# A change to a kernel

A Trainium2 kernel in raw Bass. Each change is traced through the code before it is run; then its result is given, and at the end why.

## The inputs

From the reference program:

~~~python
kernel_name = 'mk_adj_ffn_d1_adj_r2_c61a5a'
~~~

The reference program's inputs, by name, type and shape:

~~~text
x: float32 [8, 1024, 128]
adj: int32 [8, 1024, 1024]
L0_gnn_W: float32 [128, 128]
L0_gnn_a: float32 [1, 256]
L0_ffn_Wr: float32 [128, 8]
L0_ffn_br: float32 [8]
L0_ffn_W1: float32 [8, 128, 128]
L0_ffn_b1: float32 [8, 128]
L0_ffn_g1: float32 [8, 128]
L0_ffn_be1: float32 [8, 128]
L0_ffn_m1: float32 [8, 128]
L0_ffn_v1: float32 [8, 128]
L0_ffn_W2: float32 [8, 128, 128]
L0_ffn_b2: float32 [8, 128]
L0_ffn_g2: float32 [8, 128]
L0_ffn_be2: float32 [8, 128]
L0_ffn_m2: float32 [8, 128]
L0_ffn_v2: float32 [8, 128]
L0_ffn_Wo: float32 [8, 128, 128]
L0_ffn_bo: float32 [8, 128]
~~~

## The kernel

This version passes the check below. Parts that the changes do not touch are left out, as marked.

~~~python
from contextlib import ExitStack
import concourse.bass as bass
from concourse import mybir
P = 128
F32 = mybir.dt.float32
F32R = mybir.dt.float32r
BF16 = mybir.dt.bfloat16
I32 = mybir.dt.int32
ALU = mybir.AluOpType
ACT = mybir.ActivationFunctionType
AX_X = mybir.AxisListType.X
LN_EPS = 1e-5
BN_EPS = 1e-3
SLOPE = 0.2
MASKED = 1e30
LAG = 3
def gat_moe(nc, x, adj, gnn_W, gnn_a, Wr, br, W1, b1, g1, be1, m1, v1, W2, b2, g2, be2, m2, v2, Wo, bo, out):
    B, N, D = x.shape
    E, _, H = W1.shape
    U = N // P
    NT = N // P
    assert B == 8 and U == 8 and E == 8 and D == P and H == P
    TOK = B * P
    HALF = TOK // 2
# ... lines 25 to 27 left out
    with ctx:
        def sb(name, shape, dt=F32):
            return ctx.enter_context(nc.sbuf_tensor(name, shape, dt))
        def sem(name):
            return ctx.enter_context(nc.semaphore(name))
        ident = sb("ident", [P, P])
        minus_half = sb("minus_half", [P, 2 * E])
        big = sb("big", [P, 1])
        neg_r = sb("neg_r", [P, B, N])
        neg_r02 = sb("neg_r02", [P, B, N])
        neg_l08 = sb("neg_l08", [P, B * U])
        h_all = sb("h_all", [P, B, NT, D])
        adj_t = sb("adj_t", [P, 2, N], I32)
        x_t = sb("x_t", [P, 4, D])
        mask = sb("mask", [P, N], BF16)
        score = sb("score", [P, N])
        probs = sb("probs", [P, N])
        probsT = sb("probsT", [P, NT, P])
        row_min = sb("row_min", [P, 2])
        row_sum = sb("row_sum", [P, 2])
        row_rcp = sb("row_rcp", [P, 2])
        x1 = sb("x1", [P, 3 * TOK])
        stats = sb("stats", [P, 6])
        pro_stats = sb("pro_stats", [P, NT, 6])
        pro_mv = sb("pro_mv", [P, 2, NT, 2])
        pro_var = sb("pro_var", [P, 2, NT])
        pro_rstd = sb("pro_rstd", [P, NT])
        mean_var = sb("mean_var", [P, B, 2])
        var_eps = sb("var_eps", [P, B])
        rstd = sb("rstd", [P, B])
        xn_y = sb("xn_y", [P, TOK])
        xT_hi = sb("xT_hi", [P, TOK], F32R)
        xT_lo = sb("xT_lo", [P, TOK], F32R)
        hidden = sb("hidden", [P, 2, TOK])
        a1, a2 = hidden[:, 0], hidden[:, 1]
        a1_hi = sb("a1_hi", [P, TOK], F32R)
        a1_lo = sb("a1_lo", [P, TOK], F32R)
        a2_hi = sb("a2_hi", [P, TOK], F32R)
        a2_lo = sb("a2_lo", [P, TOK], F32R)
# ... lines 67 to 69 left out
        W2_hi = sb("W2_hi", [P, E * H], F32R)
        W2_lo = sb("W2_lo", [P, E * H], F32R)
# ... lines 72 to 97 left out
        yc_T = sb("yc_T", [P, P])
        pro_x = hidden
        pro_xn = xn_y
        pro_xnT = x1[:, TOK:2 * TOK]
        s2_b = xn_y[:]
        W1_raw = x1[:, 2 * TOK:3 * TOK]
        Wo_raw = h_all[:, B - 1]
        W2_raw = route_b[:].rearrange("p e h -> p (e h)")
        bank = ctx.enter_context(nc.psum_tensor("bank", [P, 8, 512], F32))
        za = bank[:, 0:2, :].rearrange("p a n -> p (a n)")
        zb = bank[:, 2:4, :].rearrange("p a n -> p (a n)")
        yb = bank[:, 4:6, :].rearrange("p a n -> p (a n)")
# ... lines 110 to 112 left out
        adj_loaded = [sem(f"adj_loaded{i}") for i in range(2)]
# ... lines 114 to 119 left out
        consts = sem("consts")
# ... lines 121 to 130 left out
        s2_ready = sem("s2_ready")
        W1_hi_ready = sem("W1_hi_ready")
        W2_scaled = sem("W2_scaled")
        W2_hi_ready = sem("W2_hi_ready")
        Wo_hi_ready = sem("Wo_hi_ready")
        W1_lo_ready = sem("W1_lo_ready")
        W2_lo_ready = sem("W2_lo_ready")
        Wo_lo_ready = sem("Wo_lo_ready")
        yc_psum = sem("yc_psum")
        yc_ready = sem("yc_ready")
        pst = sem("pst")
        pag = sem("pag")
        pve = sem("pve")
        prs = sem("prs")
        pxn = sem("pxn")
        pT = sem("pT")
        pTc = sem("pTc")
        ph = sem("ph")
        phc = sem("phc")
        pl = sem("pl")
        pr = sem("pr")
        prc = sem("prc")
        pr02 = sem("pr02")
        mask_ready = sem("mask_ready")
        e_ready = sem("e_ready")
        score_ready = sem("score_ready")
# ... lines 157 to 165 left out
        rstd_ready = sem("rstd_ready")
        xn_ready = sem("xn_ready")
# ... lines 168 to 185 left out
        yc2_ready = sem("yc2_ready")
        y_ready = sem("y_ready")
# ... lines 188 to 195 left out
        hi2_ready = sem("hi2_ready")
        lo2_ready = sem("lo2_ready")
        z3_done = sem("z3_done")
        def runs(first, last, v):
            return not isinstance(v, int) or first <= v <= last
        def turn(u, s, lag):
            return (u - 1, s - lag) if s >= lag else (u - 2, s - lag + E)
        def early(u, s):
            return isinstance(u, int) and u == 1 and s < LAG
        def await_turns(eng, semaphore, value):
            if not isinstance(value, int) or value > 0:
                eng.wait_ge(semaphore, value)
        def over_groups(eng, body, last):
            body(1)
            with eng.Fori(2, U) as u:
                body(u)
            for u in range(U, last + 1):
                body(u)
        block = ctx.enter_context(nc.Block())
        @block.sync
        def _(sp):
            def load_tile(u, s, wait):
                n = 8 * u + s
                if wait:
                    sp.wait_ge(mask_ready, n - 1)
                sp.dma_start(adj_t[:, s % 2, :], adj[s, bass.ds(u * P, P), :]).then_inc(adj_loaded[s % 2], 16)
                if not isinstance(n, int) or n >= 4:
                    sp.wait_ge(x1_ready, n - 3)
                sp.dma_start(x_t[:, s % 4, :], x[s, bass.ds(u * P, P), :]).then_inc(xt_loaded[s % 4], 16)
            def load_batch(b):
                if b >= 2:
                    sp.wait_ge(pxn, b - 1)
                sp.dma_start(pro_x[:, b % 2, :].rearrange("p (t d) -> p t d", d=D), x_tiles[b]).then_inc(
                    prox_loaded[b % 2], 16)
            load_batch(0)
            sp.sem_inc(stored, 16)
            sp.dma_start(W_sb[:], gnn_W).then_inc(gnn_loaded, 16)
            sp.dma_start(a_cols[:], gnn_a.rearrange("o (c p) -> p (o c)", c=2), allow_slow_non_contiguous=True).then_inc(gnn_loaded, 16)
            load_batch(1)
            for s in range(2):
                load_tile(0, s, False)
            sp.wait_ge(rows_clear, 1)
            for i, v in enumerate((v1, v2, g1, g2, b1, b2, m1, m2, be1, be2)):
                sp.dma_start(prm_rows[i * E:(i + 1) * E, :], v).then_inc(prm_loaded, 16)
            sp.dma_start(W1_raw.rearrange("p (e h) -> p e h", e=E), W1.rearrange("e d h -> d e h")).then_inc(w_loaded, 16)
            sp.dma_start(route_b[:], W2.rearrange("e d h -> d e h")).then_inc(w_loaded, 16)
            sp.dma_start(Wo_raw, Wo.rearrange("e h d -> h e d")).then_inc(w_loaded, 16)
            sp.dma_start(Wr_sb[:], Wr).then_inc(w_loaded, 16)
            sp.dma_start(br_b[:], br.partition_broadcast(P)).then_inc(w_loaded, 16)
            sp.dma_start(bo_sb[:], bo).then_inc(w_loaded, 16)
            for b in range(2, B):
                load_batch(b)
                load_tile(0, b, True)
            def store(g):
                sp.wait_ge(out_ready, g + 1)
                slot = x1[:, bass.ds((g % 3) * TOK, TOK)].rearrange("p (b d) -> p b d", b=B)
                sp.dma_start(out_groups[g] if isinstance(g, int) else
                             out_groups[bass.ds(g, 1)].rearrange("t p b d -> (t p) b d"), slot).then_inc(stored, 16)
            for s in range(8):
                load_tile(1, s, True)
            with sp.Fori(2, U) as u:
                for s in range(8):
                    load_tile(u, s, True)
                store(u - 2)
            store(U - 2)
            store(U - 1)
            sp.wait_ge(stored, 16 * (U + 1))
        @block.gpsimd
        def _(pool):
            nc.gpsimd.memset(ident[:], 0.0).then_inc(consts, 1)
            nc.gpsimd.memset(minus_half[:], -0.5).then_inc(consts, 1)
            nc.gpsimd.memset(big[:], MASKED).then_inc(consts, 1)
            nc.gpsimd.memset(prm_rows[:], 0.0).then_inc(rows_clear, 1)
            nc.gpsimd.memset(t2_diag[:], 0.0).then_inc(consts, 1)
            pool.wait_ge(consts, 4)
            nc.gpsimd.affine_select(out=ident[:], in_=ident[:], compare_op=ALU.not_equal, fill=1.0, base=0,
                                    pattern=[[-1, P]], channel_multiplier=1).then_inc(ident_ready, 1)
            tt = nc.gpsimd.tensor_tensor
            def score_table(b):
                pool.wait_ge(prc, b + 1)
                nc.gpsimd.tensor_scalar(neg_r02[:, b], neg_r[:, b], SLOPE, 1.0, ALU.mult, ALU.mult).then_inc(pr02, 1)
            def batch_normalise(b):
                pool.wait_ge(pve, b + 1)
                if b >= 1:
                    pool.wait_ge(pxn, b)
                tt(pro_rstd[:], pro_var[:, b % 2], minus_half[:, 0:NT], ALU.pow).then_inc(prs, 1)
                pool.wait_ge(prs, b + 1)
                if b >= 1:
                    pool.wait_ge(pT, 2 * b)
                for t in range(NT):
                    last = nc.gpsimd.tensor_scalar(pro_xn[:, t * D:(t + 1) * D], pro_x[:, b % 2, t * D:(t + 1) * D],
                                                   pro_mv[:, b % 2, t, 0:1], pro_rstd[:, t:t + 1], ALU.subtract, ALU.mult)
                last.then_inc(pxn, 1)
            batch_normalise(0)
            batch_normalise(1)
            score_table(0)
            batch_normalise(2)
            score_table(1)
            pair = [prm[:, 2 * E * i:2 * E * (i + 1)] for i in range(5)]
            pool.wait_ge(prm_ready, 1)
            nc.gpsimd.tensor_scalar(bn_t[:], pair[0], BN_EPS, None, ALU.add).then_inc(bn_step, 1)
            pool.wait_ge(bn_step, 1)
            tt(bn_s[:], bn_t[:], minus_half[:], ALU.pow).then_inc(bn_step, 1)
            pool.wait_ge(bn_step, 2)
            tt(bn_s[:], bn_s[:], pair[1], ALU.mult).then_inc(bn_step, 1)
            tt(bn_t[:], pair[2], pair[3], ALU.subtract).then_inc(bn_step, 1)
            pool.wait_ge(bn_step, 4)
            tt(bn_t[:], bn_t[:], bn_s[:], ALU.mult).then_inc(bn_step, 1)
            pool.wait_ge(bn_step, 5)
            tt(bn_t[:], bn_t[:], pair[4], ALU.add).then_inc(bn_step, 1)
            pool.wait_ge(bn_step, 6)
            nc.gpsimd.tensor_scalar(neg_t2[:], bn_t[:, E:2 * E], -1.0, None, ALU.mult).then_inc(bn_step, 1)
            nc.gpsimd.tensor_copy(t2_diag[:, 0:E * E:E + 1], bn_t[:, E:2 * E]).then_inc(bn_step, 1)
            for b in range(3, B):
                batch_normalise(b)
                score_table(b - 1)
                if b == 5:
                    pool.wait_ge(Wo_hi_ready, 1)
                    tt(Wo_lo[:], Wo_raw.rearrange("p e d -> p (e d)"), Wo_hi[:].bitcast(F32), ALU.subtract).then_inc(Wo_lo_ready, 1)
                if b == 6:
                    pool.wait_ge(W1_hi_ready, 1)
                    tt(W1_lo[:], W1_raw, W1_hi[:].bitcast(F32), ALU.subtract).then_inc(W1_lo_ready, 1)
            score_table(B - 1)
            pool.wait_ge(s2_ready, 1)
            tt(W2_raw, W2_raw, s2_b, ALU.mult).then_inc(W2_scaled, 1)
            pool.wait_ge(W2_hi_ready, 1)
            tt(W2_lo[:], W2_raw, W2_hi[:].bitcast(F32), ALU.subtract).then_inc(W2_lo_ready, 1)
            def group_rstd(g):
                pool.wait_ge(var_ready, g + 1)
                await_turns(pool, xn_ready, g)
                nc.gpsimd.tensor_tensor(rstd[:], var_eps[:], minus_half[:, 0:B], ALU.pow).then_inc(rstd_ready, 1)
            def group_sum(g):
                pool.wait_ge(xn_ready, g + 1)
                await_turns(pool, meanT_psum, g)
                tt(node_sum[:], xn_y[:, 0:TOK // 2], xn_y[:, TOK // 2:TOK], ALU.add).then_inc(sum_step, 1)
                pool.wait_ge(sum_step, 3 * g + 1)
                tt(node_sum[:, 0:TOK // 4], node_sum[:, 0:TOK // 4], node_sum[:, TOK // 4:TOK // 2], ALU.add).then_inc(sum_step, 1)
                pool.wait_ge(sum_step, 3 * g + 2)
                tt(node_sum[:, 0:P], node_sum[:, 0:P], node_sum[:, P:2 * P], ALU.add).then_inc(sum_step, 1)
            def iteration(u):
                for s in range(8):
                    if s == 1 and runs(0, U - 1, u - 1):
                        group_rstd(u - 1)
                    if s == 2 and runs(0, U - 1, u - 1):
                        group_sum(u - 1)
                    ge, e = turn(u, s, LAG + 1)
                    if runs(0, U - 1, ge):
                        pool.wait_ge(hi2_ready, E * ge + e + 1)
                        tt(a2_lo[:], a2, a2_hi[:].bitcast(F32), ALU.subtract).then_inc(lo2_ready, 1)
            over_groups(pool, iteration, U + 1)
        @block.scalar
        def _(act):
            def relu1(u, s):
                g, e = turn(u, s, LAG)
                if not runs(0, U - 1, g):
                    return
                k = E * g + e
                act.wait_ge(z1_ready, k + 1)
                await_turns(act, lo1_ready, k)
                nc.scalar.activation(a1, za, ACT.Relu, bias=bn_t[:, e:e + 1], scale=bn_s[:, e:e + 1]).then_inc(a1_ready, 1)
            def hi1(u, s):
                g, e = turn(u, s, LAG)
                if not runs(0, U - 1, g):
                    return
                k = E * g + e
                act.wait_ge(a1_ready, k + 1)
                await_turns(act, z2_ready, k)
                nc.scalar.activation(a1_hi[:], a1, ACT.Copy).then_inc(hi1_ready, 1)
            def hi2(u, s):
                g, e = turn(u, s, LAG + 1)
                if not runs(0, U - 1, g):
                    return
                k = E * g + e
                act.wait_ge(a2_ready, k + 1)
                await_turns(act, z3_done, k)
                nc.scalar.activation(a2_hi[:], a2, ACT.Copy).then_inc(hi2_ready, 1)
            def copy_pT(u, s, half):
                b = (s - 1) % 8
                m = 8 * u + s - 1
                if not runs(0, 8 * U - 1, m):
                    return
                act.wait_ge(pt_psum, 2 * m + half + 1)
                if half == 0:
                    await_turns(act, o_ready, m)
                nc.scalar.activation(probsT[:, 4 * half:4 * half + 4].rearrange("p t i -> p (t i)"), ptb, ACT.Copy).then_inc(pt_copied, 1)
            def add_edges(u, s):
                if not runs(0, U - 1, u):
                    return
                n = 8 * u + s
                act.wait_ge(adj_loaded[s % 2], 16 * (4 * u + s // 2 + 1))
                await_turns(act, score_ready, n)
                nc.scalar.activation(mask[:], adj_t[:, s % 2, :], ACT.Relu, bias=big[:, 0:1], scale=-MASKED).then_inc(mask_ready, 1)
            def exponentials(u, s):
                if not runs(0, U - 1, u):
                    return
                n = 8 * u + s
                act.wait_ge(score_ready, n + 1)
                await_turns(act, pt_psum, 2 * n)
                nc.scalar.activation(probs[:], score[:], ACT.Exp, bias=row_min[:, s % 2:s % 2 + 1], scale=-1.0,
                                     accum_out=row_sum[:, s % 2:s % 2 + 1]).then_inc(p_ready, 1)
            def step(u, s):
                    n = 8 * u + s
                    g = u - 1
                    if s == LAG + 1 and runs(0, U - 1, g):
                        act.wait_ge(rb_psum, g + 1)
                        await_turns(act, a2_ready, 8 * g)
                        nc.scalar.activation(route_b[:].rearrange("p e f -> p (e f)"), zb, ACT.Copy).then_inc(rb_ready, 1)
                    copy_pT(u, s, 0)
                    if early(u, s):
                        copy_pT(u, s, 1)
                    add_edges(u, s)
                    relu1(u, s)
                    if s == LAG and runs(0, U - 1, g):
                        act.wait_ge(meanT_psum, g + 1)
                        nc.scalar.activation(meanT[:], ob[:, 0:P], ACT.Copy).then_inc(meanT_ready, 1)
                    if not early(u, s):
                        copy_pT(u, s, 1)
                    hi1(u, s)
                    if s == LAG - 1 and runs(0, U - 1, g):
                        act.wait_ge(xT_psum, g + 1)
                        nc.scalar.activation(xT_hi[:], za, ACT.Copy).then_inc(xhi_ready, 1)
                    if s == LAG and runs(0, U - 1, g):
                        act.wait_ge(loff_ready, g + 1)
                        nc.scalar.activation(route_e[:], logit_off[:], ACT.Exp, accum_out=route_sum[:]).then_inc(re_ready, 1)
                    exponentials(u, s)
                    hi2(u, s)
            for b in range(B + 1):
                if b >= 1:
                    copy_pT(0, b - 1, 0)
                for i in range(2 if b < B else 0):
                    act.wait_ge(pT, 2 * b + i + 1)
                    if b >= 1 and i == 0:
                        act.wait_ge(ph, b)
                    half = slice(i * HALF, (i + 1) * HALF)
                    nc.scalar.activation(pro_xnT[:, half], za[:, half], ACT.Copy).then_inc(pTc, 1)
                if b == B:
                    act.wait_ge(s2_psum, 1)
                    nc.scalar.activation(s2_b, za, ACT.Copy).then_inc(s2_ready, 1)
                if b >= 1:
                    if b == 1:
                        act.wait_ge(consts, 4)
                    add_edges(0, b - 1)
                    copy_pT(0, b - 1, 1)
                if b < B:
                    act.wait_ge(pl, 2 * b + 2)
                    if b == B - 1:
                        act.wait_ge(Wo_lo_ready, 1)
                    nc.scalar.activation(h_all[:, b], pro_h[:, :, 0:D], ACT.Copy).then_inc(phc, 1)
                if b == 5:
                    act.wait_ge(yc_psum, 1)
                    nc.scalar.activation(y_const[:], bank[0:E, 0, 0:D], ACT.Copy).then_inc(yc_ready, 1)
                if b >= 1:
                    exponentials(0, b - 1)
                if b < B:
                    act.wait_ge(pr, b + 1)
                    nc.scalar.activation(neg_r[:, b], za, ACT.Copy).then_inc(prc, 1)
                if b == 1:
                    act.wait_ge(prm_psum, 1)
                    nc.scalar.activation(prm[:], bank[:, 6, 0:10 * E], ACT.Copy).then_inc(prm_ready, 1)
                if b == 4:
                    act.wait_ge(w_loaded, 16 * 6)
                    nc.scalar.activation(Wo_hi[:], Wo_raw.rearrange("p e d -> p (e d)"), ACT.Copy).then_inc(Wo_hi_ready, 1)
                if b == 5:
                    nc.scalar.activation(W1_hi[:], W1_raw, ACT.Copy).then_inc(W1_hi_ready, 1)
            def iteration(u):
                for s in range(8):
                    if u is not None and not (isinstance(u, int) and u > U and s > 5):
                        step(u, s)
                    if isinstance(u, int) and u == 1 and s == 0:
                        act.wait_ge(W2_scaled, 1)
                        nc.scalar.activation(W2_hi[:], W2_raw, ACT.Copy).then_inc(W2_hi_ready, 1)
            over_groups(act, iteration, U + 1)
        @block.vector
        def _(dve):
# ... lines 470 to 474 left out
            def batch(b):
                return pro_x[:, b % 2, :].rearrange("p (t d) -> p t d", d=D)
            def batch_stats(b):
                dve.wait_ge(prox_loaded[b % 2], 16 * (b // 2 + 1))
                for t in range(NT):
                    last = v.bn_stats(pro_stats[:, t, :], batch(b)[:, t, :])
                last.then_inc(pst, 1)
                dve.wait_ge(pst, b + 1)
                if b >= 2:
                    dve.wait_ge(pxn, b - 1)
                for t in range(NT):
                    last = v.bn_aggr(pro_mv[:, b % 2, t, :], pro_stats[:, t, :])
                last.then_inc(pag, 1)
                dve.wait_ge(pag, b + 1)
                v.tensor_scalar(pro_var[:, b % 2], pro_mv[:, b % 2, :, 1], LN_EPS, None, ALU.add).then_inc(pve, 1)
            def batch_scores(b):
                dve.wait_ge(ph, b + 1)
                v.tensor_scalar(neg_r_col[:], pro_h[:, :, D + 1], -1.0, None, ALU.mult).then_inc(pl, 1)
                v.tensor_scalar(neg_l08[:, b * U:(b + 1) * U], pro_h[:, :, D], -(1.0 - SLOPE), None, ALU.mult).then_inc(pl, 1)
            def x1_tile(um, b):
                return x1[:, bass.ds((um % 3) * TOK + b * D, D)]
            def gate2(u, s):
# ... lines 497 to 500 left out
                dve.wait_ge(z2_ready, k + 1)
                await_turns(dve, lo2_ready, k)
                if e == 0:
                    dve.wait_ge(rb_ready, ge + 1)
                v.scalar_tensor_tensor(a2.rearrange("p (b f) -> p b f", b=B),
                                       zb.rearrange("p (b f) -> p b f", b=B), neg_t2[:, e:e + 1],
                                       route_b[:, e:e + 1, :].to_broadcast([P, B, P]),
                                       ALU.max, ALU.mult).then_inc(a2_ready, 1)
            def step(u, s):
                    g = u - 1
# ... lines 511 to 516 left out
                    if old:
# ... lines 518 to 522 left out
                        v.scalar_tensor_tensor(x1_tile(um, b2_), ob[:, 0:D], row_rcp[:, c:c + 1], x_t[:, b2_ % 4, :],
                                               ALU.mult, ALU.add).then_inc(x1_ready, 1)
                    if old:
                        dve.wait_ge(x1_ready, m2_ + 1)
                        await_turns(dve, mv_ready, m2_)
                        if b2_ == 0:
                            await_turns(dve, xn_ready, um)
                    if live:
                        await_turns(dve, p_ready, n)
                        v.scalar_tensor_tensor(score[:], neg_r[:, s], neg_l08[:, bass.ds(s * U + u, 1)], neg_r02[:, s],
                                               ALU.add, ALU.min).then_inc(e_ready, 1)
                    if old:
                        v.bn_stats(stats[:], x1_tile(um, b2_)).then_inc(stats_ready, 1)
                        dve.wait_ge(stats_ready, m2_ + 1)
                    if live:
                        dve.wait_ge(e_ready, n + 1)
                        dve.wait_ge(mask_ready, n + 1)
                    m = n - 1
                    if runs(0, 8 * U - 1, m):
                        dve.wait_ge(p_ready, m + 1)
                        v.reciprocal(row_rcp[:, 1 - c:2 - c], row_sum[:, 1 - c:2 - c]).then_inc(rcp_ready, 1)
                    if old:
                        v.bn_aggr(mean_var[:, b2_, :], stats[:]).then_inc(mv_ready, 1)
                    if live:
                        v.tensor_tensor_reduce(score[:], score[:], mask[:], 1.0, 3e38, ALU.add, ALU.min,
                                               row_min[:, c:c + 1]).then_inc(score_ready, 1)
                    if s == 1 and runs(0, U - 1, g):
                        dve.wait_ge(mv_ready, 8 * g + 8)
                        v.tensor_scalar(var_eps[:], mean_var[:, :, 1], LN_EPS, None, ALU.add).then_inc(var_ready, 1)
                    if s == LAG and runs(0, U - 1, g):
                        dve.wait_ge(lg_psum, g + 1)
                        await_turns(dve, loff_ready, g)
                        v.scalar_tensor_tensor(logits[:], za[:, 0:E], 1.0 / B, br_b[:], ALU.mult, ALU.add).then_inc(lg_ready, 1)
                    if s == LAG and runs(0, U - 1, g):
                        dve.wait_ge(lg_ready, g + 1)
                        v.reduce_max(logit_max[:], logits[:], AX_X).then_inc(lmax_ready, 1)
                        dve.wait_ge(lmax_ready, g + 1)
                        v.tensor_scalar(logit_off[:], logits[:], logit_max[:], None, ALU.subtract).then_inc(loff_ready, 1)
                    gate2(u, s)
                    if s == LAG and runs(0, U - 1, g):
                        dve.wait_ge(re_ready, g + 1)
                        await_turns(dve, route_ready, g)
                        v.reciprocal(route_rcp[:], route_sum[:]).then_inc(rr_ready, 1)
                        dve.wait_ge(rr_ready, g + 1)
                        v.tensor_scalar(route[:], route_e[:], route_rcp[:], None, ALU.mult).then_inc(route_ready, 1)
                    ge, e = turn(u, s, LAG)
                    if runs(0, U - 1, ge):
                        k = E * ge + e
                        dve.wait_ge(hi1_ready, k + 1)
                        v.tensor_tensor(a1_lo[:], a1, a1_hi[:].bitcast(F32), ALU.subtract).then_inc(lo1_ready, 1)
                    if s == LAG - 1 and runs(0, U - 1, g):
                        dve.wait_ge(xhi_ready, g + 1)
                        v.tensor_tensor(xT_lo[:], za, xT_hi[:].bitcast(F32), ALU.subtract).then_inc(xlo_ready, 1)
                    if s == LAG + 2 and runs(0, U - 1, u - 2):
                        dve.wait_ge(yT_psum, u - 1)
                        slot = x1[:, bass.ds(((u - 2) % 3) * TOK, TOK)]
                        v.tensor_tensor(slot, slot, za, ALU.add).then_inc(out_ready, 1)
                    if s == LAG + 3 and runs(0, U - 1, g):
                        dve.wait_ge(rT_psum, g + 1)
                        v.tensor_copy(routeT[:], za[0:E, 0:P]).then_inc(rT_ready, 1)
                    if s == LAG + 4 and runs(0, U - 1, g):
                        dve.wait_ge(yc2_psum, g + 1)
                        await_turns(dve, y_ready, g)
                        v.tensor_copy(yc_T[:], za[:, 0:P]).then_inc(yc2_ready, 1)
                    if s == LAG - 2 and runs(0, U - 1, g):
                        dve.wait_ge(rstd_ready, g + 1)
                        for b in range(B):
                            last = v.tensor_scalar(xn_y[:, b * D:(b + 1) * D], x1_tile(g, b), mean_var[:, b, 0:1],
                                                   rstd[:, b:b + 1], ALU.subtract, ALU.mult)
                        last.then_inc(xn_ready, 1)
                    if s == LAG + 1 and runs(0, U - 1, u - 2):
                        dve.wait_ge(z3_done, 8 * (u - 1))
                        dve.wait_ge(yc2_ready, u - 1)
                        v.tensor_tensor(xn_y[:].rearrange("p (b f) -> p b f", b=B), yb.rearrange("p (b f) -> p b f", b=B),
                                        yc_T[:].unsqueeze(1).to_broadcast([P, B, P]), ALU.add).then_inc(y_ready, 1)
            batch_stats(0)
            batch_stats(1)
            for b in range(B + 1):
                if b >= 1:
                    dve.wait_ge(pr02, b)
                    step(0, b - 1)
                if b < B:
                    batch_scores(b)
                if b + 2 < B:
                    batch_stats(b + 2)
            dve.wait_ge(pxn, B)
            def iteration(u):
                for s in range(8):
                    if not (isinstance(u, int) and u > U and s > 5):
                        step(u, s)
            over_groups(dve, iteration, U + 1)
        @block.tensor
        def _(pe):
# ... lines 616 to 620 left out
            def three(z, w_hi, w_lo, a_hi, a_lo, clear=True, close=True):
                for w, a, first, final in ((w_hi, a_hi, clear, False), (w_hi, a_lo, False, False), (w_lo, a_hi, False, close)):
                    for i in range(2):
                        last = mm(z[:, i * HALF:(i + 1) * HALF], w, a[:, i * HALF:(i + 1) * HALF], start=first, stop=final)
                return last
            def transpose_group(src, done):
                for b in range(B):
                    last = nc.tensor.transpose(za[:, b * P:(b + 1) * P], src[:, b * P:(b + 1) * P], ident[:])
                last.then_inc(done, 1)
            def layer1(u, s):
                g, e = turn(u, s, LAG)
# ... lines 632 to 642 left out
                if s == 0 and runs(0, U - 1, u - 2):
                    pe.wait_ge(yc2_ready, u - 1)
                await_turns(pe, a1_ready, k)
                w = slice(e * H, (e + 1) * H)
                three(za, W1_hi[:, w], W1_lo[:, w], xT_hi[:], xT_lo[:]).then_inc(z1_ready, 1)
                return k
            def transpose_probs(u, s, half):
                m = 8 * u + s - 1
                if not runs(0, 8 * U - 1, m):
                    return
                if half == 0:
                    pe.wait_ge(p_ready, m + 1)
                await_turns(pe, pt_copied, 2 * m + half)
                for t in range(4):
                    q = 4 * half + t
                    last = nc.tensor.transpose(ptb[:, t * P:(t + 1) * P], probs[:, q * P:(q + 1) * P], ident[:])
                last.then_inc(pt_psum, 1)
            def layer3(u, s):
                g, e = turn(u, s, LAG + 2)
                if not runs(0, U - 1, g):
                    return
                k = E * g + e
                pe.wait_ge(lo2_ready, k + 1)
                if e == 0:
                    await_turns(pe, y_ready, g)
                w = slice(e * D, (e + 1) * D)
                three(yb, Wo_hi[:, w], Wo_lo[:, w], a2_hi[:], a2_lo[:], e == 0, e == E - 1).then_inc(z3_done, 1)
            def layer2(u, s):
                g, e = turn(u, s, LAG + 1)
                if not runs(0, U - 1, g):
                    return
                k = E * g + e
                pe.wait_ge(lo1_ready, k + 1)
                await_turns(pe, a2_ready, k)
                if e == 0:
                    pe.wait_ge(rb_ready, g + 1)
                w = slice(e * H, (e + 1) * H)
                three(zb, W2_hi[:, w], W2_lo[:, w], a1_hi[:], a1_lo[:]).then_inc(z2_ready, 1)
            def attend(u, s, halves=(0, 1)):
# ... lines 682 to 686 left out
                for i in halves:
# ... lines 688 to 694 left out
                    if i == 1:
                        last.then_inc(o_ready, 1)
            def step(u, s):
                    g = u - 1
                    mine = runs(0, U - 1, g)
                    transpose_probs(u, s, 0)
                    k1 = layer1(u, s)
                    if s == LAG and mine:
                        pe.wait_ge(sum_step, 3 * g + 3)
                        await_turns(pe, x1_ready, 8 * u + s - 1 if runs(0, 8 * U, 8 * u + s - 1) else 8 * U)
                        nc.tensor.transpose(ob[:, 0:P], node_sum[:, 0:P], ident[:]).then_inc(meanT_psum, 1)
                    layer2(u, s)
                    transpose_probs(u, s, 1)
                    if s >= LAG - 1 and s != LAG + 1 and k1 is not None:
                        pe.wait_ge(a1_ready, k1 + 1)
                    if s == LAG - 1 and mine:
                        pe.wait_ge(xn_ready, g + 1)
                        transpose_group(xn_y, xT_psum)
                    if s == LAG and mine:
                        pe.wait_ge(meanT_ready, g + 1)
                        mm(za[:, 0:E], meanT[:], Wr_sb[:], start=True, stop=True).then_inc(lg_psum, 1)
                    if s == LAG + 2 and runs(0, U - 1, u - 2):
                        pe.wait_ge(y_ready, u - 1)
                        transpose_group(xn_y, yT_psum)
                    if s == LAG + 3 and mine:
                        mm(za[0:E, 0:P], route[:], ident[:], start=True, stop=True).then_inc(rT_psum, 1)
                    if s == LAG + 4 and mine:
                        pe.wait_ge(rT_ready, g + 1)
                        mm(za[:, 0:P], y_const[:], routeT[:], start=True, stop=True).then_inc(yc2_psum, 1)
                    layer3(u, s)
                    attend(u, s)
                    if s == LAG and mine:
                        pe.wait_ge(route_ready, g + 1)
                        await_turns(pe, a2_ready, 8 * g)
                        for e in range(E):
                            last = nc.tensor.transpose(zb[:, e * P:(e + 1) * P], route[:, e:e + 1].to_broadcast([P, P]), ident[:])
                        last.then_inc(rb_psum, 1)
            for b in range(B + 1):
                if b >= 1:
                    if b == 2:
                        pe.wait_ge(prm_ready, 1)
                    transpose_probs(0, b - 1, 0)
                if b < B:
                    pe.wait_ge(pxn, b + 1)
                    if b == 0:
                        pe.wait_ge(WT_ready, 1)
                        pe.wait_ge(wl_ready, 1)
                    else:
                        pe.wait_ge(prc, b)
                    for t in range(NT):
                        last = nc.tensor.transpose(za[:, t * P:(t + 1) * P], pro_xn[:, t * D:(t + 1) * D], ident[:])
                        if t % 4 == 3:
                            last.then_inc(pT, 1)
                else:
                    pe.wait_ge(bn_step, 8)
                    pe.wait_ge(prc, B)
                    for e in range(E):
                        last = nc.tensor.transpose(za[:, e * P:(e + 1) * P], bn_s[:, E + e:E + e + 1].to_broadcast([P, P]), ident[:])
                    last.then_inc(s2_psum, 1)
                if b >= 1:
                    transpose_probs(0, b - 1, 1)
                if b < B:
                    if b >= 1:
                        pe.wait_ge(phc, b)
                    for t in range(NT):
                        if t % 4 == 0:
                            pe.wait_ge(pTc, 2 * b + t // 4 + 1)
                        last = mm(pro_h[:, t, 0:D + 2], pro_xnT[:, t * P:(t + 1) * P], W_aug[:, 0:D + 2], start=True, stop=True)
                    last.then_inc(ph, 1)
                if b == 5:
                    pe.wait_ge(bn_step, 8)
# ... lines 766 to 771 left out
                if b < B:
# ... lines 773 to 775 left out
                    for t in range(NT):
                        last = nc.tensor.transpose(za[:, t * P:(t + 1) * P], neg_r_col[:, t:t + 1].to_broadcast([P, P]), ident[:])
                    last.then_inc(pr, 1)
                if b >= 1:
                    attend(0, b - 1, (1,))
# ... lines 781 to 783 left out
            def iteration(u):
                for s in range(8):
                    if isinstance(u, int) and u == 1 and s == LAG:
                        pe.wait_ge(W1_lo_ready, 1)
                        pe.wait_ge(s2_ready, 1)
                    if isinstance(u, int) and u == 1 and s == LAG + 1:
                        pe.wait_ge(W2_lo_ready, 1)
                        pe.wait_ge(Wo_lo_ready, 1)
                        pe.wait_ge(yc_ready, 1)
                    if not (isinstance(u, int) and u > U and s > 5):
                        step(u, s)
            over_groups(pe, iteration, U + 1)
_INS = ["x", "adj", "L0_gnn_W", "L0_gnn_a", "L0_ffn_Wr", "L0_ffn_br", "L0_ffn_W1", "L0_ffn_b1", "L0_ffn_g1",
        "L0_ffn_be1", "L0_ffn_m1", "L0_ffn_v1", "L0_ffn_W2", "L0_ffn_b2", "L0_ffn_g2", "L0_ffn_be2", "L0_ffn_m2",
        "L0_ffn_v2", "L0_ffn_Wo", "L0_ffn_bo"]
def kernel(**inputs):
# ... lines 800 to 804 left out
    for name in _INS:
        a = np.ascontiguousarray(inputs[name])
        arrays["in_" + name] = a
        args.append(nc.dram_tensor("in_" + name, a.shape, mybir.dt.from_np(a.dtype), kind="ExternalInput").ap())
    out = nc.dram_tensor("out_0", arrays["in_x"].shape, F32, kind="ExternalOutput").ap()
# ... lines 810 to 813 left out
~~~

## The check

Each version is built for the chip and then run in the instruction-level simulator with its race detector on. The run must end, and the outputs must be finite and agree with the reference within bounds. A version can fail by a data race, a semaphore race, a deadlock, NaN or inf, wrong values, a read of memory that it has not written, or a refusal by the build. The simulator fills memory that was never written with NaN and refuses most reads of bytes that still belong to an earlier tile.

## Change 1, to the kernel above

~~~diff
--- before.py
+++ after.py
@@ -32,14 +32,13 @@
             return ctx.enter_context(nc.semaphore(name))
         ident = sb("ident", [P, P])
         minus_half = sb("minus_half", [P, 2 * E])
-        big = sb("big", [P, 1])
         neg_r = sb("neg_r", [P, B, N])
         neg_r02 = sb("neg_r02", [P, B, N])
         neg_l08 = sb("neg_l08", [P, B * U])
         h_all = sb("h_all", [P, B, NT, D])
         adj_t = sb("adj_t", [P, 2, N], I32)
         x_t = sb("x_t", [P, 4, D])
-        mask = sb("mask", [P, N], BF16)
+        mask = sb("mask", [P, 2, N], BF16)
         score = sb("score", [P, N])
         probs = sb("probs", [P, N])
         probsT = sb("probsT", [P, NT, P])
@@ -52,6 +51,7 @@
         pro_mv = sb("pro_mv", [P, 2, NT, 2])
         pro_var = sb("pro_var", [P, 2, NT])
         pro_rstd = sb("pro_rstd", [P, NT])
+        pro_shift = sb("pro_shift", [P, NT])
         mean_var = sb("mean_var", [P, B, 2])
         var_eps = sb("var_eps", [P, B])
         rstd = sb("rstd", [P, B])
@@ -142,6 +142,7 @@
         pag = sem("pag")
         pve = sem("pve")
         prs = sem("prs")
+        psh = sem("psh")
         pxn = sem("pxn")
         pT = sem("pT")
         pTc = sem("pTc")
@@ -224,7 +225,7 @@
                 sp.dma_start(x_t[:, s % 4, :], x[s, bass.ds(u * P, P), :]).then_inc(xt_loaded[s % 4], 16)
             def load_batch(b):
                 if b >= 2:
-                    sp.wait_ge(pxn, b - 1)
+                    sp.wait_ge(pxn, 2 * b - 2)
                 sp.dma_start(pro_x[:, b % 2, :].rearrange("p (t d) -> p t d", d=D), x_tiles[b]).then_inc(
                     prox_loaded[b % 2], 16)
             load_batch(0)
@@ -264,33 +265,33 @@
         def _(pool):
             nc.gpsimd.memset(ident[:], 0.0).then_inc(consts, 1)
             nc.gpsimd.memset(minus_half[:], -0.5).then_inc(consts, 1)
-            nc.gpsimd.memset(big[:], MASKED).then_inc(consts, 1)
             nc.gpsimd.memset(prm_rows[:], 0.0).then_inc(rows_clear, 1)
             nc.gpsimd.memset(t2_diag[:], 0.0).then_inc(consts, 1)
-            pool.wait_ge(consts, 4)
+            pool.wait_ge(consts, 3)
             nc.gpsimd.affine_select(out=ident[:], in_=ident[:], compare_op=ALU.not_equal, fill=1.0, base=0,
                                     pattern=[[-1, P]], channel_multiplier=1).then_inc(ident_ready, 1)
             tt = nc.gpsimd.tensor_tensor
             def score_table(b):
                 pool.wait_ge(prc, b + 1)
                 nc.gpsimd.tensor_scalar(neg_r02[:, b], neg_r[:, b], SLOPE, 1.0, ALU.mult, ALU.mult).then_inc(pr02, 1)
-            def batch_normalise(b):
+            def batch_rstd(b):
                 pool.wait_ge(pve, b + 1)
                 if b >= 1:
-                    pool.wait_ge(pxn, b)
+                    pool.wait_ge(pxn, 2 * b)
                 tt(pro_rstd[:], pro_var[:, b % 2], minus_half[:, 0:NT], ALU.pow).then_inc(prs, 1)
-                pool.wait_ge(prs, b + 1)
-                if b >= 1:
-                    pool.wait_ge(pT, 2 * b)
-                for t in range(NT):
-                    last = nc.gpsimd.tensor_scalar(pro_xn[:, t * D:(t + 1) * D], pro_x[:, b % 2, t * D:(t + 1) * D],
-                                                   pro_mv[:, b % 2, t, 0:1], pro_rstd[:, t:t + 1], ALU.subtract, ALU.mult)
-                last.then_inc(pxn, 1)
-            batch_normalise(0)
-            batch_normalise(1)
+            def edges(u, s):
+                if not runs(0, U - 1, u):
+                    return
+                n = 8 * u + s
+                pool.wait_ge(adj_loaded[s % 2], 16 * (4 * u + s // 2 + 1))
+                await_turns(pool, score_ready, n - 1)
+                nc.gpsimd.tensor_scalar(mask[:, s % 2], adj_t[:, s % 2, :], 0, MASKED, ALU.is_equal, ALU.mult).then_inc(mask_ready, 1)
+            batch_rstd(0)
+            batch_rstd(1)
+            edges(0, 0)
             score_table(0)
-            batch_normalise(2)
-            score_table(1)
+            batch_rstd(2)
+            edges(0, 1)
             pair = [prm[:, 2 * E * i:2 * E * (i + 1)] for i in range(5)]
             pool.wait_ge(prm_ready, 1)
             nc.gpsimd.tensor_scalar(bn_t[:], pair[0], BN_EPS, None, ALU.add).then_inc(bn_step, 1)
@@ -307,14 +308,17 @@
             nc.gpsimd.tensor_scalar(neg_t2[:], bn_t[:, E:2 * E], -1.0, None, ALU.mult).then_inc(bn_step, 1)
             nc.gpsimd.tensor_copy(t2_diag[:, 0:E * E:E + 1], bn_t[:, E:2 * E]).then_inc(bn_step, 1)
             for b in range(3, B):
-                batch_normalise(b)
-                score_table(b - 1)
+                score_table(b - 2)
+                batch_rstd(b)
+                edges(0, b - 1)
                 if b == 5:
                     pool.wait_ge(Wo_hi_ready, 1)
                     tt(Wo_lo[:], Wo_raw.rearrange("p e d -> p (e d)"), Wo_hi[:].bitcast(F32), ALU.subtract).then_inc(Wo_lo_ready, 1)
                 if b == 6:
                     pool.wait_ge(W1_hi_ready, 1)
                     tt(W1_lo[:], W1_raw, W1_hi[:].bitcast(F32), ALU.subtract).then_inc(W1_lo_ready, 1)
+            score_table(B - 2)
+            edges(0, B - 1)
             score_table(B - 1)
             pool.wait_ge(s2_ready, 1)
             tt(W2_raw, W2_raw, s2_b, ALU.mult).then_inc(W2_scaled, 1)
@@ -334,14 +338,15 @@
                 tt(node_sum[:, 0:P], node_sum[:, 0:P], node_sum[:, P:2 * P], ALU.add).then_inc(sum_step, 1)
             def iteration(u):
                 for s in range(8):
+                    edges(u, s)
+                    ge, e = turn(u, s, LAG + 2)
+                    if runs(0, U - 1, ge) and not (isinstance(u, int) and (u > U or (u == U and s > 0))):
+                        pool.wait_ge(hi2_ready, E * ge + e + 1)
+                        tt(a2_lo[:], a2, a2_hi[:].bitcast(F32), ALU.subtract).then_inc(lo2_ready, 1)
                     if s == 1 and runs(0, U - 1, u - 1):
                         group_rstd(u - 1)
                     if s == 2 and runs(0, U - 1, u - 1):
                         group_sum(u - 1)
-                    ge, e = turn(u, s, LAG + 1)
-                    if runs(0, U - 1, ge):
-                        pool.wait_ge(hi2_ready, E * ge + e + 1)
-                        tt(a2_lo[:], a2, a2_hi[:].bitcast(F32), ALU.subtract).then_inc(lo2_ready, 1)
             over_groups(pool, iteration, U + 1)
         @block.scalar
         def _(act):
@@ -378,13 +383,6 @@
                 if half == 0:
                     await_turns(act, o_ready, m)
                 nc.scalar.activation(probsT[:, 4 * half:4 * half + 4].rearrange("p t i -> p (t i)"), ptb, ACT.Copy).then_inc(pt_copied, 1)
-            def add_edges(u, s):
-                if not runs(0, U - 1, u):
-                    return
-                n = 8 * u + s
-                act.wait_ge(adj_loaded[s % 2], 16 * (4 * u + s // 2 + 1))
-                await_turns(act, score_ready, n)
-                nc.scalar.activation(mask[:], adj_t[:, s % 2, :], ACT.Relu, bias=big[:, 0:1], scale=-MASKED).then_inc(mask_ready, 1)
             def exponentials(u, s):
                 if not runs(0, U - 1, u):
                     return
@@ -403,7 +401,6 @@
                     copy_pT(u, s, 0)
                     if early(u, s):
                         copy_pT(u, s, 1)
-                    add_edges(u, s)
                     relu1(u, s)
                     if s == LAG and runs(0, U - 1, g):
                         act.wait_ge(meanT_psum, g + 1)
@@ -419,6 +416,15 @@
                         nc.scalar.activation(route_e[:], logit_off[:], ACT.Exp, accum_out=route_sum[:]).then_inc(re_ready, 1)
                     exponentials(u, s)
                     hi2(u, s)
+            def batch_normalise(b):
+                act.wait_ge(psh, b + 1)
+                if b >= 1:
+                    act.wait_ge(pT, 2 * b)
+                for t in range(NT // 2, NT):
+                    last = nc.scalar.activation(pro_xn[:, t * D:(t + 1) * D], pro_x[:, b % 2, t * D:(t + 1) * D], ACT.Identity,
+                                                bias=pro_shift[:, t:t + 1], scale=pro_rstd[:, t:t + 1])
+                last.then_inc(pxn, 1)
+            batch_normalise(0)
             for b in range(B + 1):
                 if b >= 1:
                     copy_pT(0, b - 1, 0)
@@ -432,10 +438,9 @@
                     act.wait_ge(s2_psum, 1)
                     nc.scalar.activation(s2_b, za, ACT.Copy).then_inc(s2_ready, 1)
                 if b >= 1:
-                    if b == 1:
-                        act.wait_ge(consts, 4)
-                    add_edges(0, b - 1)
                     copy_pT(0, b - 1, 1)
+                if 1 <= b + 1 < B:
+                    batch_normalise(b + 1)
                 if b < B:
                     act.wait_ge(pl, 2 * b + 2)
                     if b == B - 1:
@@ -481,12 +486,23 @@
                 last.then_inc(pst, 1)
                 dve.wait_ge(pst, b + 1)
                 if b >= 2:
-                    dve.wait_ge(pxn, b - 1)
+                    dve.wait_ge(pxn, 2 * b - 2)
                 for t in range(NT):
                     last = v.bn_aggr(pro_mv[:, b % 2, t, :], pro_stats[:, t, :])
                 last.then_inc(pag, 1)
                 dve.wait_ge(pag, b + 1)
                 v.tensor_scalar(pro_var[:, b % 2], pro_mv[:, b % 2, :, 1], LN_EPS, None, ALU.add).then_inc(pve, 1)
+            def batch_normalise(b):
+                dve.wait_ge(prs, b + 1)
+                if b >= 1:
+                    dve.wait_ge(pxn, 2 * b)
+                v.scalar_tensor_tensor(pro_shift[:], pro_mv[:, b % 2, :, 0], -1.0, pro_rstd[:], ALU.mult, ALU.mult).then_inc(psh, 1)
+                if b >= 1:
+                    dve.wait_ge(pT, 2 * b)
+                for t in range(NT // 2):
+                    last = v.tensor_scalar(pro_xn[:, t * D:(t + 1) * D], pro_x[:, b % 2, t * D:(t + 1) * D],
+                                           pro_mv[:, b % 2, t, 0:1], pro_rstd[:, t:t + 1], ALU.subtract, ALU.mult)
+                last.then_inc(pxn, 1)
             def batch_scores(b):
                 dve.wait_ge(ph, b + 1)
                 v.tensor_scalar(neg_r_col[:], pro_h[:, :, D + 1], -1.0, None, ALU.mult).then_inc(pl, 1)
@@ -544,7 +560,7 @@
                     if old:
                         v.bn_aggr(mean_var[:, b2_, :], stats[:]).then_inc(mv_ready, 1)
                     if live:
-                        v.tensor_tensor_reduce(score[:], score[:], mask[:], 1.0, 3e38, ALU.add, ALU.min,
+                        v.tensor_tensor_reduce(score[:], score[:], mask[:, c], 1.0, 3e38, ALU.add, ALU.min,
                                                row_min[:, c:c + 1]).then_inc(score_ready, 1)
                     if s == 1 and runs(0, U - 1, g):
                         dve.wait_ge(mv_ready, 8 * g + 8)
@@ -595,17 +611,30 @@
                         dve.wait_ge(yc2_ready, u - 1)
                         v.tensor_tensor(xn_y[:].rearrange("p (b f) -> p b f", b=B), yb.rearrange("p (b f) -> p b f", b=B),
                                         yc_T[:].unsqueeze(1).to_broadcast([P, B, P]), ALU.add).then_inc(y_ready, 1)
+                    if s == LAG - 2 and runs(0, U - 1, g):
+                        dve.wait_ge(rstd_ready, g + 1)
+                        for b in range(B):
+                            last = v.tensor_scalar(xn_y[:, b * D:(b + 1) * D], x1_tile(g, b), mean_var[:, b, 0:1],
+                                                   rstd[:, b:b + 1], ALU.subtract, ALU.mult)
+                        last.then_inc(xn_ready, 1)
+                    ge, e = turn(u, s, LAG + 1)
+                    if isinstance(u, int) and u >= U and runs(0, U - 1, ge):
+                        dve.wait_ge(hi2_ready, E * ge + e + 1)
+                        v.tensor_tensor(a2_lo[:], a2, a2_hi[:].bitcast(F32), ALU.subtract).then_inc(lo2_ready, 1)
             batch_stats(0)
+            batch_normalise(0)
             batch_stats(1)
             for b in range(B + 1):
                 if b >= 1:
                     dve.wait_ge(pr02, b)
                     step(0, b - 1)
+                if b + 1 < B:
+                    batch_normalise(b + 1)
                 if b < B:
                     batch_scores(b)
                 if b + 2 < B:
                     batch_stats(b + 2)
-            dve.wait_ge(pxn, B)
+            dve.wait_ge(pxn, 2 * B)
             def iteration(u):
                 for s in range(8):
                     if not (isinstance(u, int) and u > U and s > 5):
@@ -735,7 +764,7 @@
                         pe.wait_ge(prm_ready, 1)
                     transpose_probs(0, b - 1, 0)
                 if b < B:
-                    pe.wait_ge(pxn, b + 1)
+                    pe.wait_ge(pxn, 2 * b + 2)
                     if b == 0:
                         pe.wait_ge(WT_ready, 1)
                         pe.wait_ge(wl_ready, 1)
~~~

### Trace

1. The hunks in order.
   - `big` goes; `mask` becomes `[P, 2, N]`; `pro_shift [P, NT]` and semaphore `psh` are added.
   - SP: `load_batch` waits `pxn >= 2 * b - 2`.
   - Pool: one `consts` increment fewer and a wait of 3. `batch_rstd` keeps only the pow. `edges` computes the mask on Pool, and the prologue calls are reordered.
   - Pool loop: `edges` first, then `a2_lo` at `LAG + 2` with a cut-off at `u == U, s > 0`.
   - Scalar: `add_edges` removed; `batch_normalise` writes tiles 4..7 of `pro_xn`.
   - Vector: `batch_normalise` writes `pro_shift` and tiles 0..3; `pxn` waits are doubled; the score reads `mask[:, c]`.
   - Vector `step`: after the `y_ready` block, a block at `s == LAG - 2` writing `xn_y`, and a tail `a2_lo` for `u >= U`.
   - PE: waits `pxn >= 2 * b + 2`.

2. Constants. `consts` now gets increments from `ident`, `minus_half` and `t2_diag`, which makes 3 and matches `pool.wait_ge(consts, 3)`. The removed `act.wait_ge(consts, 4)` guarded only `big`. Other waits on `consts`, if any, would be in omitted lines. SBUF growth is 2 KiB for `mask` plus 32 bytes for `pro_shift`, less `big`.

3. Can `pxn` with two incrementers be met by the wrong pair? Each batch gives one increment from Vector and one from Scalar. For b=1, Vector runs `dve.wait_ge(pxn, 2 * b)`, that is 2, before `pro_shift`. Scalar runs `act.wait_ge(psh, b + 1)`, that is 2, and `psh` follows that wait. Neither batch-1 increment can precede both batch-0 increments. The same holds for b=4 (8) and b=7 (14). All waiters use even values: PE 2, 4, ..., 16; SP 2 for b=2 up to 12 for b=7; the end 16. The even-value waits settle this.

4. `pro_shift` and `pro_rstd` reuse. Pool rewrites `pro_rstd` for b after `pxn >= 2b`, when both engines have finished batch b-1. Vector rewrites `pro_shift` after the same value. Scalar's own read of `pro_rstd` is reached through `prs` to Vector to `psh`. The overwrite of `pro_xn` waits `pT >= 2 * b`, which is all transposes of batch b-1. Sound. `ACT.Identity` with per-partition bias and scale computes x·rstd − mean·rstd, the same function as before.

5. Mask slots. `edges(u, s)` waits `score_ready >= n - 1`, so score n-2, the previous reader of slot `s % 2`, has finished. For n=0 and n=1 no wait is needed; n=2 waits 1; n=63 waits 62. The score waits `mask_ready >= n + 1`. Slot `c` is defined in omitted lines; its use with `row_min[:, c:c + 1]`, which Scalar reads at `s % 2`, fits `s % 2`. SP reloads `adj_t` after `mask_ready >= n - 1`, the mask of n-2. The Pool operands are all in SBUF, so the GpSimd ban on PSUM is not touched.

6. Does the reordered prologue stall? Pool's `batch_rstd(1)` needs `pve` 2 and `pxn` 2. Vector reaches `batch_normalise(0)` after `batch_stats(0)`, then does `batch_stats(1)`. `batch_rstd(2)` needs `pve` 3, from `batch_stats(2)` at the end of Vector's b=0, after `batch_normalise(1)` and `batch_scores(0)`; `prs` 2 is already given. `step(0, 0)` needs `pr02` 1 and `mask_ready` 1, both issued earlier on Pool. At b=5 Pool waits for `Wo_hi_ready`, which Scalar gives at the end of b=4; that needs score 4, whose mask was `edges(0, 3)` in Pool's b=4 trip. No cycle appears.

7. Tail split of `a2_lo`. At u=8, s=0 Pool's turn with lag 5 is (6, 3); Vector's with lag 4 is (6, 4). So Pool ends at k=51 and Vector starts at k=52, contiguous. `lo2_ready` from two engines stays ordered: `hi2` for k waits `z3_done >= k`, and layer 3 of k-1 waits `lo2_ready >= k`. In the steady state `gate2` of k waits `lo2_ready >= k`, supplied by Pool in the same step after `edges`, whose `score_ready` wait asks only for an earlier score. This also closes.

8. The added `xn_y` block. The kernel before the change already contains, ahead of the `s == LAG + 1` block, `if s == LAG - 2 and runs(0, U - 1, g):` with eight `tensor_scalar` writes to `xn_y` and `last.then_inc(xn_ready, 1)`. Is that copy removed somewhere in the diff? The hunk headers run `-544 +560` and `-595 +611`, both an offset of 16, and the hunk at 595 removes only `dve.wait_ge(pxn, B)`. The first copy therefore stays.

9. Trip u=1, s=1, g=0. The first copy waits `rstd_ready >= 1`, writes all 1024 columns of `xn_y`, and raises `xn_ready` to 1. The `LAG + 1` block does not run at s=1. The second copy's wait `rstd_ready >= 1` is already met, so it writes the same columns again and raises `xn_ready` to 2. Nothing stands between the copies that waits on a reader.

10. Readers for g=0. Pool's `group_sum(0)` does `pool.wait_ge(xn_ready, g + 1)`, that is 1, then reads `xn_y[:, 0:TOK // 2]` and the other half. PE at s=2 does `pe.wait_ge(xn_ready, g + 1)`, again 1, then transposes `xn_y` into `za`. Both are released by the first copy, while the second copy is still to write. Could another wait order PE or Pool after the second copy? Pool's next wait is `meanT_psum` at g, skipped for 0, so its read has no order with the rewrite. Equal values do not supply an order.

11. Trip u=2, g=1. `xn_ready` is 2 before the group begins, so Pool's wait for 2 passes without group 1's normalisation. `group_sum(1)` can then read old `xn_y`, and its remaining wait on `meanT_psum` concerns `node_sum`. At g=3 the count is 6 against a wait of 4. `group_rstd`'s `await_turns(pool, xn_ready, g)` is loosened likewise, so `rstd` may be rewritten during the second copy. Stale sums and wrong routing are possible, but they come later than trip u=1.

12. Weighing. The prologue, mask slots, `pxn` counts and `a2_lo` handover hold on the printed lines. The certain fault is the duplicated normalisation: in group 0 the second write to `xn_y` is unordered with Pool's sum, which waits only for `xn_ready >= 1`. Its extra increments also make later waits pass early, which could surface as wrong values, but the unordered access is met first. The `xn_ready` increments come from one engine in order, so a semaphore race ranks lower. The forecast is a data race on `xn_y` in the first trip after the prologue.

Verdict before the run: it fails with a data race (chance of passing: 3 in 100).

### Result

The version deadlocked.

~~~text
DeadlockException: Deadlock detected!
simulate(): machine quiescent with 6 timeline(s) still parked — deadlock:
  Core 0: DVE waits for PL, PL waits for ACT, ACT waits for DVE.
  The program has branches, so an instruction said to be still to come may never run.
  Core 0: DVE is stuck at I-1607 (EventSemaphore, just before kernel.py:559): mask_ready (Sem147) is 8 and must be >= 9. PL I-387 (TensorScalarPtr, kernel.py:288) would add 1, but comes 2 instructions after I-384, where PL is stuck; 15 more instructions would add to it.
  Core 0: PL is stuck at I-384 (TensorTensor, kernel.py:326): W2_hi_ready (Sem126) is 0 and must be >= 1. ACT I-752 (Activation, kernel.py:471) would add 1, but comes 2 instructions after I-749, where ACT is stuck.
  Core 0: ACT is stuck at I-749 (EventSemaphore, just before kernel.py:392): score_ready (Sem149) is 8 and must be >= 9. DVE I-4032 (ISA, kernel.py:563) would add 1, but comes 4 instructions after I-1607, where DVE is stuck; 15 more instructions would add to it.
  Core 0: PE is stuck at I-2814 (EventSemaphore, just before kernel.py:687): p_ready (Sem150) is 8 and must be >= 9. ACT I-750 (Activation, kernel.py:392) would add 1, but comes 1 instruction after I-749, where ACT is stuck; 15 more instructions would add to it.
  Core 0: SP is stuck at I-121 (DMACopy, kernel.py:222): mask_ready (Sem147) is 8 and must be >= 9. PL I-387 (TensorScalarPtr, kernel.py:288) would add 1, but comes 2 instructions after I-384, where PL is stuck; 15 more instructions would add to it.
~~~

## Trying a fix

DVE holds `mask_ready` 8 and needs 9, the mask of n=8. Change 1 moved that producer to Pool, behind Pool's wait `W2_hi_ready >= 1`, which has 0. Scalar issues `W2_hi` only after `step(1, 0)`, whose `exponentials(1, 0)` needs `score_ready` 9 and has 8. DVE gives that score only after mask 9, so the three engines form a ring. The repair must supply `W2_hi` before that exponential. Its sole wait, `W2_scaled`, follows prologue work, so Scalar can issue it ahead of `step`; Pool's order stays. The `Wo_hi_ready` and `W1_hi_ready` handovers close inside the prologue. Steps 8 to 11 separately name a duplicate `xn_y` block, which raises `xn_ready` twice a group; the added copy is the faulty line and goes too.

~~~diff
--- before.py
+++ after.py
@@ -465,9 +465,9 @@
             def iteration(u):
                 for s in range(8):
-                    if u is not None and not (isinstance(u, int) and u > U and s > 5):
-                        step(u, s)
                     if isinstance(u, int) and u == 1 and s == 0:
                         act.wait_ge(W2_scaled, 1)
                         nc.scalar.activation(W2_hi[:], W2_raw, ACT.Copy).then_inc(W2_hi_ready, 1)
+                    if u is not None and not (isinstance(u, int) and u > U and s > 5):
+                        step(u, s)
             over_groups(act, iteration, U + 1)
         @block.vector
@@ -612,10 +612,4 @@
                         v.tensor_tensor(xn_y[:].rearrange("p (b f) -> p b f", b=B), yb.rearrange("p (b f) -> p b f", b=B),
                                         yc_T[:].unsqueeze(1).to_broadcast([P, B, P]), ALU.add).then_inc(y_ready, 1)
-                    if s == LAG - 2 and runs(0, U - 1, g):
-                        dve.wait_ge(rstd_ready, g + 1)
-                        for b in range(B):
-                            last = v.tensor_scalar(xn_y[:, b * D:(b + 1) * D], x1_tile(g, b), mean_var[:, b, 0:1],
-                                                   rstd[:, b:b + 1], ALU.subtract, ALU.mult)
-                        last.then_inc(xn_ready, 1)
                     ge, e = turn(u, s, LAG + 1)
                     if isinstance(u, int) and u >= U and runs(0, U - 1, ge):
~~~

Scalar now gives `W2_hi_ready` before it needs score 9, so Pool reaches `edges(1, 0)` and the ring opens. `W2_scaled` needs `s2_ready` and `prc` 8, both already issued by Scalar, so the earlier wait brings no new ring. With one `xn_y` block, `xn_ready` is again g + 1 per group. The remaining risk is a hidden fault in the main loop or in the tail handover of `a2_lo`, which no run has reached; on the printed lines both close. Chance of passing: 82 in 100.

The patched version passed the check.

The run confirms that the ring is gone and that the patched kernel, with one `xn_y` block, passes in the simulator (not run on a chip). It cures the fault and keeps the mask on Pool. Neither hunk was tested alone. Scalar's `step(1, 0)` now starts only after Pool's W2 scaling and the `W2_hi` copy, an overlap given up. Moving Pool's `W2_hi_ready` wait and `W2_lo` behind `edges(1, 0)` would open the ring too. So the sentence before the run that the repair must supply `W2_hi` before that exponential was too strict.

## Why change 1 failed

The rule comes from the code's waits: an engine issues in order, so a wait may not stand ahead of an increment that the awaited work itself needs. The kernel before the change kept it because Scalar ran `add_edges(u, s)` within `step(1, 0)`, ahead of its exponential, so the mask of n=8 did not stand behind Pool's wait for `W2_hi_ready`.

The second rule concerns the count. A wait for g + 1 stands for g + 1 finished groups only if each group increments once, after its last write. The kernel before the change had a single block that raised `xn_ready`.

A chip would hang too (not run). The waits of the ring are unsatisfiable on any schedule, which the Trainium skill's page on debugging hangs lists as a cause of hangs.

The trace in hindsight. Step 6 went wrong. It stopped at `Wo_hi_ready` in Pool's b=5 trip and concluded "No cycle appears", without running the lines after `score_table(B - 1)`. Those lines were unchanged, but the masks had moved behind them. Following `pool.wait_ge(W2_hi_ready, 1)` to its increment on Scalar shows the ring in printed code. Step 5 checked the mask counts but not what stands before the ninth increment. Step 12's "hold" for the prologue therefore covers too much: the way out of the prologue did not.

Steps 8 to 11 found a real second defect, the doubled block. Its race was not seen in a run: the deadlock stops the kernel in trip u=1, s=0, and the duplicate first runs at s=1. The patched version removed it together with the ring. Ranking it first in step 12 was wrong on that order alone. Step 11 also went too far in saying that `rstd` may be rewritten during the second copy: `group_rstd(g)` first waits for `var_ready` at g + 1, which Vector raises one trip later, behind both copies of the group before in its own queue.

To carry over. When a producer of a semaphore moves to another engine, list every wait already on that engine ahead of its first increments in each loop, and follow each one to its own increment to see whether that needs the moved producer.
